# A change to a kernel

A Trainium2 kernel in Tile for eight cores. Each change is traced through the code before it is run; then its result is given, and at the end why.

## The inputs

From the reference program:

~~~python
kernel_name = 'mk_adaln_ffn_d1_seqx_r8_fa4d2c'
_drawn_inputs = setup_float32
def setup_float32(seed: int=0):
    np.random.seed(seed)
    _w = jnp.asarray
    def _rec_inputs():
        import jax
        import jax.numpy as jnp
        _rk = jax.random.key(0)
        x = -0.000125 + 0.9999 * jax.random.normal(jax.random.fold_in(_rk, 1), (128, 32, 512), jnp.float32)
        _lenS = 32 - jax.random.randint(jax.random.fold_in(_rk, 7), (128,), 0, max(1, 32 // 4) + 1, jnp.int32)
        _lenS2 = 32 - jax.random.randint(jax.random.fold_in(_rk, 8), (128,), 0, max(1, 32 // 4) + 1, jnp.int32)
        cond_128 = 0.0061147 + 1.02565 * jax.random.normal(jax.random.fold_in(_rk, 11), (128, 128), jnp.float32)
        fside_S_0 = -0.022604 + 0.987366 * jax.random.normal(jax.random.fold_in(_rk, 12), (32,), jnp.float32)
        return (x, cond_128, fside_S_0)
    x, cond_128, fside_S_0 = _rec_inputs()
    def _L0_cond_setup():
        import jax, jax.numpy as jnp
        import numpy as np
        from jax import lax
        N, C_IN, L = (32, 32, 512)
        C_OUT, K, GROUPS = (32, 9, 4)
        C_DIM, PAD, STRIDE = (128, 4, 1)
        key = jax.random.key(0)
        k1, k2, k3, k4, k5 = jax.random.split(key, 5)
        x = jax.random.normal(k1, (N, C_IN, L), dtype=jnp.float32)
        c = jax.random.normal(k2, (N, C_DIM), dtype=jnp.float32)
        weight = jax.random.normal(k3, (C_OUT, C_IN // GROUPS, K), dtype=jnp.float32)
        c_weight = jax.random.normal(k4, (C_OUT, C_DIM), dtype=jnp.float32)
        bias = jax.random.normal(k5, (C_OUT,), dtype=jnp.float32)
        return {'x': x, 'c': c, 'weight': weight, 'c_weight': c_weight, 'bias': bias}
    _L0_cond_all = _L0_cond_setup()
    _L0_cond_in = {k: v for k, v in _L0_cond_all.items() if k in ('weight', 'c_weight')}
    del _L0_cond_all
    def _L0_ffn_setup():
        import jax, jax.numpy as jnp
        import numpy as np
        D = 512
        F = 1376
        B, S = (4, 256)
        key = jax.random.key(0)
        k_x, k_g, k_u, k_d = jax.random.split(key, 4)
        scale = 0.02
        return {'x': jax.random.normal(k_x, (B, S, D), dtype=jnp.float32), 'W_gate': jax.random.normal(k_g, (F, D), dtype=jnp.float32) * scale, 'W_up': jax.random.normal(k_u, (F, D), dtype=jnp.float32) * scale, 'W_down': jax.random.normal(k_d, (D, F), dtype=jnp.float32) * scale}
    _L0_ffn_all = _L0_ffn_setup()
    _L0_ffn_in = {k: v for k, v in _L0_ffn_all.items() if k in ('W_gate', 'W_up', 'W_down')}
    del _L0_ffn_all
    return {'x': x, 'cond_128': cond_128, 'fside_S_0': fside_S_0, 'L0_cond_weight': _L0_cond_in['weight'], 'L0_cond_c_weight': _L0_cond_in['c_weight'], 'L0_ffn_W_gate': _L0_ffn_in['W_gate'], 'L0_ffn_W_up': _L0_ffn_in['W_up'], 'L0_ffn_W_down': _L0_ffn_in['W_down']}
def setup_float32(seed=0):
    import zlib
    import numpy as np
    out = dict(_drawn_inputs(seed))
    spreads = {}
    factors = {}
    for name, (base, spread) in spreads.items():
        noise = np.random.default_rng([zlib.crc32(name.encode()), seed]).standard_normal(out[name].shape)
        drawn = base * np.exp(spread * noise) if base else spread * noise
        out[name] = jnp.asarray(drawn.astype(out[name].dtype))
    for name, factor in factors.items():
        out[name] = (out[name] * factor).astype(out[name].dtype)
    return out
def setup_inputs():
    return {k: jnp.asarray(v).astype(jnp.bfloat16) for k, v in setup_float32(0).items()}
~~~

## The kernel

This version passes the check below.

~~~python
from concourse import mybir
import concourse.bass as bass
from concourse.libnrt import PhysicalAddress, get_dma_mask_from_physical, logical_to_physical_core_id
BF = mybir.dt.bfloat16
F32 = mybir.dt.float32
ALU = mybir.AluOpType
ACTF = mybir.ActivationFunctionType
ENG = mybir.EngineType
NT = 11
TA = 384
def input_shard_spec():
    ax = ("core_a", "core_b", "hbm")
    return {"x": (ax, None, None), "cond_128": (ax, None), "L0_ffn_W_down": (ax, None)}
def kernel(tc, ins, outs):
    nc = tc.nc
    x, cond, bias = ins["x"], ins["cond_128"], ins["fside_S_0"]
    cw, ctxw = ins["L0_cond_weight"], ins["L0_cond_c_weight"]
    wg, wu, wd = ins["L0_ffn_W_gate"], ins["L0_ffn_W_up"], ins["L0_ffn_W_down"]
    ov = outs[0][:, :, :].rearrange("(r t n) c l -> t (n c) r l", r=8, t=4)
    with (
        tc.sbuf_pool(name="sb", bufs=1) as sb,
        tc.sbuf_pool(name="wk", bufs=3) as wk,
        tc.psum_pool(name="ps", bufs=2) as ps,
    ):
        mask = sb.tile([32, 4], BF, name="mask")
        ident = sb.tile([128, 128], BF, name="ident")
        cwn = sb.tile([32, 8, 9], BF, name="cwn")
        condn = sb.tile([16, 128], BF, name="condn")
        ctxn = sb.tile([32, 128], BF, name="ctxn")
        brow = sb.tile([1, 32], BF, name="brow")
        e1 = sb.tile([32, 9, 4, 8], BF, name="e1")
        e2 = sb.tile([32, 15, 32], BF, name="e2")
        wp = sb.tile([128, 5, 2, 2, 32], BF, name="wp")
        wp4 = sb.tile([128, 3, 4, 32], BF, name="wp4")
        ones = sb.tile([1, 128], BF, name="ones")
        sgd = sb.tile([1, 128], BF, name="sgd")
        tps = sb.tile([128, 48], BF, name="tps")
        ctxb = sb.tile([16, 32], BF, name="ctxb")
        sv = sb.tile([128, 512], F32, name="sv")
        ht = sb.tile([128, 4, 512], BF, name="ht")
        zero = sb.tile([128, 512], BF, name="zero")
        xr = [sb.tile([128, 4 if c else 2, 520], BF, name=f"xr{c}") for c in range(4)]
        natg = sb.tile([128, 512], BF, name="natg")
        natu = sb.tile([128, 4, 128], BF, name="natu")
        own = {m: sb.tile([128, 512], BF, name=f"own{m}") for m in "gu"}
        allw = {m: sb.tile([128, 8, 512], BF, name=f"all{m}") for m in "gu"}
        late = {(m, t): sb.tile([128, 4, 128], BF, name=f"late{m}{t}") for t in (8, 9, 10) for m in "gu"}
        latet = {(m, t): sb.tile([128, 4, 4, 32], BF, name=f"latet{m}{t}") for t in (8, 9, 10) for m in "gu"}
        wdn = sb.tile([128, 2, 352], BF, name="wdn")
        wdm = sb.tile([128, 704], BF, name="wdm")
        wdt = sb.tile([128, 8, 704], BF, name="wdt")
        xn = sb.tile([128, 4, 512], BF, name="xn")
        sg = [sb.tile([128, TA], BF, name=f"sg{t}") for t in range(NT)]
        acta = [sb.tile([128, TA], BF, name=f"acta{t}") for t in range(NT)]
        actb = sb.tile([128, NT, 512 - TA], BF, name="actb")
        pieces = [(0, 0, 512), (1, 0, 512), (2, 0, 512), (3, 0, 256), (3, 256, 256)]
        np_ = len(pieces)
        ys = [sb.tile([128, w], BF, name=f"ys{k}") for k, (_, _, w) in enumerate(pieces)]
        lands = [sb.tile([128, 8, w], BF, name=f"land{k}") for k, (_, _, w) in enumerate(pieces)]
        shared = [l[:] for l in lands] + [allw["g"][:], allw["u"][:], wdt[:]]
        with tc.collective(replica_groups=[list(range(8))], shared_outs=shared, sems=np_ + 4) as cc:
            with tc.manual_schedule():
                def pads(c):
                    nc.vector.memset(xr[c][:, :, 0:4], 0.0)
                    nc.vector.memset(xr[c][:, :, 512:520], 0.0)
                pads(0)
                nc.vector.memset(mask[:], 1.0)
                nc.vector.memset(ident[:], 1.0)
                nc.vector.memset(zero[:], 0.0)
                nc.vector.memset(ones[:], 1.0)
                nc.vector.memset(e2[:, 0:3], 0.0)
                nc.vector.memset(e2[:, 12:15], 0.0)
                nc.vector.memset(wp[:], 0.0)
                for c in (1, 2, 3):
                    pads(c)
                for m in "gu":
                    nc.vector.memset(late[m, 10][:], 0.0)
                for base, cm, st in ((0, 1, -8), (7, -1, 8)):
                    nc.gpsimd.affine_select(
                        out=mask[:], in_=mask[:], compare_op=ALU.is_ge, fill=0.0,
                        base=base, pattern=[[st, 4]], channel_multiplier=cm,
                    )
                def load_x(c):
                    xc = x[4 * c : 4 * c + 4]
                    if c:
                        eng = nc.scalar if c == 3 else nc.sync
                        eng.dma_start(out=xr[c][0:32, :, 4:516], in_=xc.rearrange("n c l -> c n l"))
                        if c == 2:
                            nc.sync.dma_start(out=xr[c][32:64, :, 3:515], in_=xc.rearrange("n c l -> c n l"))
                    else:
                        nc.sync.dma_start(
                            out=xr[c][0:64, :, 4:516], in_=xc.rearrange("(pr n) c l -> (n c) pr l", n=2)
                        )
                def shift(c):
                    if c == 0:
                        nc.vector.tensor_copy(xr[c][64:128, :, 0:519], xr[c][0:64, :, 1:520])
                    else:
                        if c != 2:
                            nc.vector.tensor_copy(xr[c][32:64, :, 0:519], xr[c][0:32, :, 1:520])
                        nc.vector.tensor_copy(xr[c][64:128, :, 0:518], xr[c][0:64, :, 2:520])
                rows = {m: w[:, :].rearrange("(a f) d -> a f d", a=4) for m, w in (("g", wg), ("u", wu))}
                quad = {m: w[:, :].rearrange("(a f) d -> f a d", a=4) for m, w in (("g", wg), ("u", wu))}
                nc.sync.dma_start(out=cwn[:], in_=cw[:, :, :])
                pid = nc.scalar.partition_id()
                load_x(0)
                nc.gpsimd.dma_start(out=ctxn[:], in_=ctxw[:, :])
                nc.gpsimd.dma_start(out=condn[:], in_=cond[:, :])
                nc.gpsimd.dma_start(out=brow[:], in_=bias[:].rearrange("(o c) -> o c", o=1))
                nc.gpsimd.memset(wdn[:, :, 344:352], 0.0)
                nc.gpsimd.affine_select(
                    out=ident[:], in_=ident[:], compare_op=ALU.is_equal, fill=0.0,
                    base=0, pattern=[[-1, 128]], channel_multiplier=1,
                )
                nc.scalar.dma_start(out=natg[:], in_=rows["g"][:, bass.ds(pid * 32, 32), :])
                load_x(1)
                load_x(2)
                nc.scalar.activation(sgd[:], ones[:], ACTF.Silu)
                warm = ps.tile([128, 512], F32, name="warm", tag="pg")
                for _ in range(6):
                    nc.tensor.matmul(warm[:], zero[:, 0:128], zero[:], start=True, stop=True)
                nc.vector.tensor_tensor(
                    e1[:],
                    cwn[:].rearrange("c i k -> c k i").unsqueeze(2).broadcast_to([32, 9, 4, 8]),
                    mask[:].unsqueeze(1).unsqueeze(3).broadcast_to([32, 9, 4, 8]),
                    ALU.mult,
                )
                nc.vector.transpose(
                    e2[:, 3:12].rearrange("p k c -> p (k c)"), e1[:].rearrange("p k g i -> p (k g i)")
                )
                shift(0)
                for j in range(2):
                    src = e2[:, j + 2 : j + 12, :].rearrange("c (p r) o -> c p r o", r=2)
                    for n in range(2):
                        q = 2 * j + n
                        nc.vector.tensor_copy(wp[32 * q : 32 * q + 32, :, :, n, :], src)
                for j in range(4):
                    nc.gpsimd.tensor_copy(
                        wp4[32 * j : 32 * j + 32].rearrange("p b s c -> p (b s) c"), e2[:, j : j + 12, :]
                    )
                def conv0(hp, prs, hs):
                    for pr in prs:
                        for h in hs:
                            for p in range(5):
                                base = 2 * h + 2 * p
                                nc.tensor.matmul(
                                    hp[:, 2 - 2 * h : 4 - 2 * h, 64 * pr : 64 * pr + 64],
                                    xr[0][:, pr, base : base + 509 : 4],
                                    wp[:, p].rearrange("p r n c -> p (r n c)"),
                                    start=(p == 0),
                                    stop=(p == 4),
                                )
                def conv(c, tag):
                    hp = ps.tile([128, 4, 128], F32, name="hp", tag=tag)
                    for n in range(4):
                        for p in range(3):
                            nc.tensor.matmul(
                                hp[:, :, 32 * n : 32 * n + 32],
                                xr[c][:, n, 4 * p : 4 * p + 509 : 4],
                                wp4[:, p].rearrange("p s c -> p (s c)"),
                                start=(p == 0),
                                stop=(p == 2),
                            )
                    return hp
                def evac(c, hp):
                    nc.vector.tensor_tensor(
                        ht[:, :, 128 * c : 128 * c + 128],
                        hp[:],
                        sv[:, 128 * c : 128 * c + 128].unsqueeze(1).broadcast_to([128, 4, 128]),
                        ALU.add,
                    )
                def petrans(src, tag, bs=range(4)):
                    pt = ps.tile([128, 128 * len(bs)], BF, name="pt", tag=tag)
                    for e, b in enumerate(bs):
                        nc.tensor.transpose(pt[:, 128 * e : 128 * e + 128], src[:, b:512:4], ident[:])
                    return pt
                for o in (0, 256):
                    ptg = petrans(natg, "pu", (o // 128, o // 128 + 1))
                    nc.scalar.copy(own["g"][:, o : o + 256], ptg[:])
                for q in range(4):
                    nc.scalar.dma_start(
                        out=natu[32 * q : 32 * q + 32],
                        in_=quad["u"][bass.ds(pid * 32, 32), :, 128 * q : 128 * q + 128],
                    )
                load_x(3)
                shift(1)
                shift(2)
                hp0 = ps.tile([128, 4, 128], F32, name="hp0", tag="h")
                conv0(hp0, [0], [0, 1])
                tp = ps.tile([128, 48], BF, name="tp", tag="y")
                nc.tensor.transpose(tp[:, 0:32], ctxn[:], ident[0:32, 0:32])
                nc.tensor.transpose(tp[:, 32:48], condn[:], ident[0:16, 0:16])
                nc.scalar.copy(tps[:], tp[:])
                pat = "R p f -> S p R f"
                for k, o in enumerate((0, 256)):
                    cc.remote_dma_broadcast_einops(
                        allw["g"][:, :, o : o + 256], own["g"][:, o : o + 256], remote_sem=cc.sems[np_ + k], repeat=pat
                    )
                conv0(hp0, [1], [0])
                sc = ps.tile([16, 32], F32, name="sc", tag="y")
                nc.tensor.matmul(sc[:], tps[:, 32:48], tps[:, 0:32], start=True, stop=False)
                nc.tensor.matmul(sc[:], ones[:, 0:16], brow[:], start=False, stop=True)
                nc.scalar.copy(ctxb[:], sc[:])
                conv0(hp0, [1], [1])
                sp = ps.tile([128, 16, 32], F32, name="sp", tag="y")
                for n in range(16):
                    nc.tensor.matmul(
                        sp[:, n, :], ident[0:16, n : n + 1].broadcast_to([16, 128]), ctxb[:], start=True, stop=True
                    )
                    if n % 8 == 7:
                        nc.scalar.copy(
                            sv[:, 32 * n - 224 : 32 * n + 32],
                            sp[:, n - 7 : n + 1, :].rearrange("p n c -> p (n c)"),
                        )
                evac(0, hp0)
                hp1 = conv(1, "h")
                evac(1, hp1)
                hp2 = conv(2, "pu")
                evac(2, hp2)
                def trans(out, src):
                    nc.vector.transpose(out, src.rearrange("p a (i b) -> p b a i", b=4))
                trans(own["u"][:].rearrange("p (b a i) -> p b a i", b=4, a=4), natu[:])
                cc.remote_dma_broadcast_einops(allw["u"][:], own["u"][:], remote_sem=cc.sems[np_ + 2], repeat=pat)
                nc.gpsimd.memset(late["g", 8][:, 0, 0:1], 0.0)
                shift(3)
                for t in (8, 9, 10):
                    nj = 32 if t < 10 else 24
                    for m in "gu":
                        for q in range(4):
                            nc.sync.dma_start(
                                out=late[m, t][32 * q : 32 * q + nj],
                                in_=quad[m][32 * t : 32 * t + nj, :, 128 * q : 128 * q + 128],
                            )
                    if t == 8:
                        for db in range(2):
                            nc.sync.dma_start(
                                out=wdn[:, db, 0:344],
                                in_=wd[32 * db : 32 * db + 32, :].rearrange("j (a f) -> a j f", a=4),
                            )
                nc.sync.dma_start(out=xn[:], in_=x[:, :, :].rearrange("(t n) c l -> (n c) t l", t=4))
                def late_trans(m, t):
                    trans(latet[m, t][:], late[m, t][:])
                def wd_trans():
                    nc.vector.transpose(
                        wdm[:].rearrange("p (t b j) -> p t b j", b=2, j=32),
                        wdn[:].rearrange("p b (t i) -> p t b i", i=32),
                    )
                    cc.remote_dma_broadcast_einops(wdt[:], wdm[:], remote_sem=cc.sems[np_ + 3], repeat=pat)
                    cc.wait_inc(cc.sems[np_ + 3], 16, acquire=[wdt[:]])
                for k in range(2):
                    cc.wait_inc(cc.sems[np_ + k], 16, acquire=[allw["g"][:, :, 256 * k : 256 * k + 256]])
                cc.wait_inc(cc.sems[np_ + 2], 16, acquire=[allw["u"][:]])
                def lhs(m, t, b):
                    if t < 8:
                        return allw[m][:, t, 128 * b : 128 * b + 128]
                    return latet[m, t][:, b].rearrange("p a i -> p (a i)")
                def proj(m, t, out, lo, hi, bs=range(4), first=True):
                    for b in bs:
                        nc.tensor.matmul(out, lhs(m, t, b), ht[:, 3 - b, lo:hi], start=(b == 0 and first), stop=(b == 3))
                def silu_a(t, pt):
                    nc.scalar.activation(sg[t][:], pt[:], ACTF.Silu)
                def gate_a(t, tag="pg"):
                    pt = ps.tile([128, TA], F32, name="pg", tag=tag)
                    proj("g", t, pt[:], 0, TA)
                    silu_a(t, pt)
                def up_a(t, tag="pu"):
                    pt = ps.tile([128, TA], F32, name="pu", tag=tag)
                    proj("u", t, pt[:], 0, TA)
                    nc.vector.tensor_tensor(acta[t][:], sg[t][:], pt[:], ALU.mult)
                two = ("pg", "h")
                pts = [ps.tile([128, TA], F32, name="pg", tag=two[t % 2]) for t in range(4)]
                for lo, hi in ((0, 256), (256, TA)):
                    for t in range(4):
                        proj("g", t, pts[t][:, lo:hi], lo, hi, (0, 1), lo == 0)
                for t in range(4):
                    proj("g", t, pts[t][:], 0, TA, (2, 3))
                    silu_a(t, pts[t])
                for t in range(4, 8):
                    gate_a(t, two[t % 2])
                hp3 = conv(3, "y")
                evac(3, hp3)
                late_trans("g", 8)
                late_trans("u", 8)
                after = {1: wd_trans}
                for e, (m, t) in enumerate((("g", 9), ("u", 9), ("g", 10), ("u", 10))):
                    after[e + 3] = lambda m=m, t=t: late_trans(m, t)
                for t in range(8):
                    up_a(t, ("pu", "h")[t % 2])
                    if t in after:
                        after[t]()
                for t in (8, 9, 10):
                    gate_a(t)
                    up_a(t)
                def down(k):
                    i, o, w = pieces[k]
                    for d in range(o, o + w, 256):
                        py = ps.tile([128, 256], F32, name="py", tag="y")
                        for t in range(NT):
                            nc.tensor.matmul(
                                py[:],
                                acta[t][:, 128 * i : 128 * i + 128] if i < 3 else actb[:, t, :],
                                wdt[:, d // 64 : d // 64 + 4, 64 * t : 64 * t + 64],
                                start=(t == 0),
                                stop=(t == NT - 1),
                            )
                        nc.vector.tensor_tensor(ys[k][:, d - o : d - o + 256], py[:], xn[:, i, d : d + 256], ALU.add)
                for k in range(3):
                    down(k)
                for ts in (range(0, 4), range(4, 8), range(8, NT)):
                    n = len(ts)
                    pb = {}
                    for m in "gu":
                        pt = ps.tile([128, 4, 128], F32, name=f"p{m}", tag=f"p{m}")
                        for e, t in enumerate(ts):
                            proj(m, t, pt[:, e, :], TA, 512)
                        pb[m] = pt
                    sb_ = wk.tile([128, 4, 128], BF, name="sgb")
                    nc.scalar.activation(sb_[:, 0:n], pb["g"][:, 0:n], ACTF.Silu)
                    nc.vector.tensor_tensor(actb[:, ts[0] : ts[0] + n], sb_[:, 0:n], pb["u"][:, 0:n], ALU.mult)
                for k in range(3, np_):
                    down(k)
            for arm in tc.SwitchCoreId([ENG.Pool, ENG.SP], n=128):
                rank = arm.logical % 8
                base = arm.logical - rank
                if rank == 0:
                    cc.wait_entry_barrier(synchronizes=[lands[0][:]])
                    for k, (i, o, w) in enumerate(pieces):
                        nc.sync.dma_start(out=ov[i][:, 0, o : o + w], in_=ys[k][:])
                        tot = sum(
                            bin(
                                get_dma_mask_from_physical(
                                    logical_to_physical_core_id(base + r, arm.node_id_4, trn_type="TRN2"),
                                    logical_to_physical_core_id(base, arm.node_id_4, trn_type="TRN2"),
                                )
                            ).count("1")
                            for r in range(1, 8)
                        )
                        cc.wait_inc(cc.sems[k], tot, acquire=[lands[k][:]])
                        nc.sync.dma_start(
                            out=ov[i][:, 1:8, o : o + w], in_=lands[k][:, 1:8, :]
                        )
                else:
                    pd = logical_to_physical_core_id(base, arm.node_id_4, trn_type="TRN2")
                    pa = PhysicalAddress.from_phys(pd, node_id=arm.node_id_4)
                    mask = get_dma_mask_from_physical(arm.pa.phys, pd)
                    for k in range(np_):
                        cc.remote_dma(
                            lands[k][:, rank, :],
                            ys[k][:],
                            remote_sem=cc.sems[k],
                            pid=pa.pnc,
                            routing_id=pa.rid,
                            dma_engine_mask=mask,
                        )
~~~

## The check

Each version is built for the chip and then run in the instruction-level simulator with its race detector on. The run must end, and the outputs must be finite and agree with the reference within bounds. A version can fail by a data race, a semaphore race, a deadlock, NaN or inf, wrong values, a read of memory that it has not written, or a refusal by the build. The simulator fills memory that was never written with NaN and refuses most reads of bytes that still belong to an earlier tile. Tile gives a tile its slot at its first write; tiles of one tag take their slots in the order in which the code first writes them, while other ready work may be reordered; a deadlock over slots is found when the kernel is built. The race detector takes semaphore waits and drains, with what follows from them, as order. Queue order serves between TensorE's matmuls and transposes, except in the row-tile case below; on another engine it does not order a compute instruction's write after an earlier compute instruction's read, whatever the distance. It also counts as data races, when nothing orders them, two engines on one PSUM bank and 32-partition quadrant, reads included; two matmuls from different row tiles of one tiling mode into one bank and quadrant; and two Pool instructions in which different Q7 cores both read or both write the same 16 partitions, the cores being counted from each operand's start partition. A wait on an engine's compute instruction covers its earlier compute instructions. Most reads of SBUF or PSUM bytes last written under another tensor's name are refused, padding included.

## Change 1, to the kernel above

~~~diff
--- before.py
+++ after.py
@@ -71,7 +71,7 @@
                 nc.vector.memset(e2[:, 0:3], 0.0)
                 nc.vector.memset(e2[:, 12:15], 0.0)
                 nc.vector.memset(wp[:], 0.0)
-                for c in (1, 2, 3):
+                for c in (1, 2):
                     pads(c)
                 for m in "gu":
                     nc.vector.memset(late[m, 10][:], 0.0)
@@ -83,8 +83,7 @@
                 def load_x(c):
                     xc = x[4 * c : 4 * c + 4]
                     if c:
-                        eng = nc.scalar if c == 3 else nc.sync
-                        eng.dma_start(out=xr[c][0:32, :, 4:516], in_=xc.rearrange("n c l -> c n l"))
+                        nc.sync.dma_start(out=xr[c][0:32, :, 4:516], in_=xc.rearrange("n c l -> c n l"))
                         if c == 2:
                             nc.sync.dma_start(out=xr[c][32:64, :, 3:515], in_=xc.rearrange("n c l -> c n l"))
                     else:
@@ -176,12 +175,6 @@
                 for o in (0, 256):
                     ptg = petrans(natg, "pu", (o // 128, o // 128 + 1))
                     nc.scalar.copy(own["g"][:, o : o + 256], ptg[:])
-                for q in range(4):
-                    nc.scalar.dma_start(
-                        out=natu[32 * q : 32 * q + 32],
-                        in_=quad["u"][bass.ds(pid * 32, 32), :, 128 * q : 128 * q + 128],
-                    )
-                load_x(3)
                 shift(1)
                 shift(2)
                 hp0 = ps.tile([128, 4, 128], F32, name="hp0", tag="h")
@@ -195,6 +188,9 @@
                     cc.remote_dma_broadcast_einops(
                         allw["g"][:, :, o : o + 256], own["g"][:, o : o + 256], remote_sem=cc.sems[np_ + k], repeat=pat
                     )
+                for a, b in ((0, 4), (512, 520)):
+                    nc.gpsimd.memset(xr[3][0:32, :, a:b], 0.0)
+                load_x(3)
                 conv0(hp0, [1], [0])
                 sc = ps.tile([16, 32], F32, name="sc", tag="y")
                 nc.tensor.matmul(sc[:], tps[:, 32:48], tps[:, 0:32], start=True, stop=False)
@@ -211,6 +207,11 @@
                             sv[:, 32 * n - 224 : 32 * n + 32],
                             sp[:, n - 7 : n + 1, :].rearrange("p n c -> p (n c)"),
                         )
+                for q in range(4):
+                    nc.scalar.dma_start(
+                        out=natu[32 * q : 32 * q + 32],
+                        in_=quad["u"][bass.ds(pid * 32, 32), :, 128 * q : 128 * q + 128],
+                    )
                 evac(0, hp0)
                 hp1 = conv(1, "h")
                 evac(1, hp1)
~~~

### Trace

1. The hunks in order.
 - Hunk 1: the VectorE loop `for c in (1, 2)` no longer calls `pads(3)`, which zeroed columns 0:4 and 512:520 of `xr[3]` on all 128 partitions.
 - Hunk 2: `load_x` issues every c>0 load on `nc.sync`; c=3 was on scalar.
 - Hunk 3: the four `natu` loads and `load_x(3)` leave their place before `shift(1)`.
 - Hunk 4: after the two `allw["g"]` broadcasts, two `nc.gpsimd.memset` calls on `xr[3][0:32, :, a:b]`, then `load_x(3)`.
 - Hunk 5: the `natu` loads follow the `sv` copies, still on scalar.
 - No PSUM tag, pool or semaphore index changes.

2. Who writes `xr[3]`, partitions 0 to 31? The Pool memsets write columns 0..3 and 512..519. The load `out=xr[c][0:32, :, 4:516]` writes 4..515. The overlap 512..515 is a write after a write from another engine, so Tile adds a semaphore wait and the load lands last. All 520 columns hold data, zeros in 516..519. These rows are complete.

3. Who writes partitions 32 to 63? For c=3 `load_x` has no second DMA, since that is under `if c == 2`. The remaining writer is `nc.vector.tensor_copy(xr[c][32:64, :, 0:519], xr[c][0:32, :, 1:520])`. Its output ends at column 518. Column 519 was formerly zeroed by `pads(3)`, which wrote `xr[c][:, :, 512:520]` on every partition. After hunk 1 no line writes column 519 of partitions 32..63, for any of the four n.

4. Is that column read? The next statement of `shift(3)` is `tensor_copy(xr[c][64:128, :, 0:518], xr[c][0:64, :, 2:520])`. Its source spans 518 columns, 2..519, on partitions 0..63. For partitions 0..31 column 519 is the memset zero. For partition 32, n=0, input column 519 is unwritten, and it goes to partition 96, column 517. The same holds for partitions 33..63 and n=1..3: 32 x 4 = 128 elements in all. The simulator filled them with NaN.

5. Would the NaN reach the output? `conv(3, "y")` reads `xr[c][:, n, 4 * p : 4 * p + 509 : 4]`: p=0 gives 0..508, p=1 gives 4..512, p=2 gives 8..516. The largest column is 516, and column 517 is never an operand. Partitions 64..127 columns 0..517 are written by the second copy, and partitions 32..63 columns 0..516 by the first. So the numbers of the convolution would remain right; the defect is the read in the copy itself. The check names such a read as a failure whether or not its value is used later.

6. Do c=1 and c=2 share the gap? `pads(1)` and `pads(2)` still zero 512:520 on all 128 partitions. For c=2 the second DMA writes 32:64 columns 3..514 and the pads supply 0..2 and 515..519. Both sources are whole.

7. Could the new queue positions form a cycle? The SP load waits on the Pool memsets, which follow the `own["g"]` broadcasts; those wait on ScalarE copies of `ptg`. None waits on `xr[3]`. Scalar's later `natu` DMAs follow `sv` copies, which need `sp` matmuls and `ctxb`; VectorE's `trans(..., natu[:])` comes after `evac(2, hp2)`. The chain runs forward, so nothing hangs. `pid` is a scalar-engine value and is still used on scalar.

8. Are the Pool memsets legal? They address SBUF, bf16, start partition 0, so cores 0 and 1 serve partitions 0..31; the Trainium skill's GPSIMD page gives core k partitions 16k to 16k+15. The two memsets touch disjoint columns, and the same cores take the same rows. The later `shift(3)` reads on VectorE wait on the DMA through Tile's dependency tracking. No race arises here.

9. Weighing: the queue moves close. The riskiest access does not: `xr[c][0:64, :, 2:520]` at c=3 takes column 519 of partitions 32..63, which has lost its only writer. It occurs on every core and every schedule, before any output exists. NaN on the way is the same event seen through the fill value, since 517 never reaches a matmul; the read of never-written bytes comes first. The forecast is a refusal at the second copy of `shift(3)`.

Verdict before the run: it reads memory that it has not written, or goes out of bounds (chance of passing: 6 in 100).

### Result

The version read memory that it had not written, or went out of bounds.

~~~text
concourse.bass_interp.WorkerFailure: Worker process crashed during simulation: 3 (exit code 1), 4 (exit code 1), 5 (exit code 1), 6 (exit code 1), 7 (exit code 1)
Worker 3 raised RuntimeError: Attempt to read data for sbuf tensor xr3_123 (id: 26) accessed memory that's partially uninitialized
(The other workers' errors are in this exception's `raised`, and on stderr.)
~~~

## Trying a fix

Steps 3 and 4 found this fault: the message's `xr3_123` is `xr[3]`, whose column 519 on partitions 32 to 63 lost its writer. A repair must supply that zero; widening the new Pool memset keeps the pads off VectorE and the loads moved.

~~~diff
--- before.py
+++ after.py
@@ -190,5 +190,5 @@
                     )
                 for a, b in ((0, 4), (512, 520)):
-                    nc.gpsimd.memset(xr[3][0:32, :, a:b], 0.0)
+                    nc.gpsimd.memset(xr[3][0:64, :, a:b], 0.0)
                 load_x(3)
                 conv0(hp0, [1], [0])
~~~

The memset now zeroes column 519 on partitions 32 to 63, so the second copy of `shift(3)` reads only written bytes. A new risk is a Pool write before VectorE's first copy over columns 0..3 and 512..518; Tile orders these by semaphore. The two memsets stay disjoint in columns, and matching Q7 cores serve the same rows. No tile grows. A fault hidden in the moved loads is the remaining doubt, and step 7 finds no cycle there. Chance of passing: 93 in 100.

The patched version passed the check.

The run confirms that writing column 519 on partitions 32 to 63 ends the refused read; the patched version was not run on a chip. It cures the read and keeps the whole change. But "A repair must supply that zero" is too strong: no matmul uses the value, so by the code stopping the second copy's source before column 519 (`2:519` into `0:517`) at c=3 would also serve; that was not run. The moved loads passed together with the rest.

## Why change 1 failed

The rule that decides the case, that a VectorE copy's read of never-written memory is refused whether or not its value is used, comes from the check. Before the change `pads(3)` protected these lines: its `memset(xr[c][:, :, 512:520], 0.0)` covered all 128 partitions. By the code a chip's output would be unharmed, since the stray values stop in column 517 and `conv` reads at most 8 + 508 = 516. Not run on a chip.

The trace in hindsight. The forecast was right, by the right cause; steps 3 and 4 decided it, and steps 5 and 9 held that such a read is refused although no matmul uses the value. The patched version keeps the moved loads and the Pool memsets, whose partitions step 8 gave rightly as 0..31; both now cover 0..63, so Q7 cores 0 to 3 serve them. Its pass in the simulator agrees with the closings of steps 7 and 8. The trace named no second fault, and none showed.

To carry over. When a full-partition memset of padding is narrowed to some partitions, recount the column range of each later copy per partition group, including columns that a shifted copy carries along but the matmul never reads.
